# A change to a kernel

A Trainium2 kernel in raw Bass. Each change is traced through the code before it is run; then its result is given, and at the end why.

## The inputs

From the reference program:

~~~python
kernel_name = 'mk_flamingo_gated_d1_seqx_r8_8a0301'
~~~

The reference program's inputs, by name, type and shape:

~~~text
x: float32 [128, 64, 128]
ctx_1024: float32 [128, 64, 128]
g_xattn: float32 [1]
g_ffn: float32 [1]
L0_xattn_W_q: float32 [128, 128]
L0_xattn_b_q: float32 [128]
L0_xattn_W_k: float32 [128, 128]
L0_xattn_b_k: float32 [128]
L0_xattn_W_v: float32 [128, 128]
L0_xattn_b_v: float32 [128]
L0_xattn_W_o: float32 [128, 128]
L0_xattn_b_o: float32 [128]
L0_ffn_w_red: float32 [128, 16]
L0_ffn_wg: float32 [8, 16]
L0_ffn_W1: float32 [8, 128, 256]
L0_ffn_b1: float32 [8, 256]
L0_ffn_W2: float32 [8, 256, 128]
L0_ffn_b2: float32 [8, 128]
~~~

## The kernel

This version passes the check below. Parts that the changes do not touch are left out, as marked.

~~~python
from contextlib import ExitStack
import concourse.bass as bass
from concourse import mybir
ALU = mybir.AluOpType
ACT = mybir.ActivationFunctionType
F32 = mybir.dt.float32
BF16 = mybir.dt.bfloat16
U32 = mybir.dt.uint32
I32 = mybir.dt.int32
AX_X = mybir.AxisListType.X
P = 128
D = 128
H = 16
# ... lines 14 to 16 left out
N = B * S
CU = 4
CT = CU * P
NC = N // CT
NU = N // P
RT = 4
HI = H // RT
EPS = 1e-5
ISC = float(DK) ** -0.5
NE = 8
# ... lines 27 to 36 left out
LAG1, LAG2, LAGV, LAGO = 4, 10, 11, 12
# ... lines 38 to 42 left out
SLOTS = NU + LAGO
# ... lines 44 to 50 left out
def gated_block(nc, x, ctx_in, g_xattn, g_ffn, W_q, b_q, W_k, b_k, W_v, b_v, W_o, b_o, w_red, wg, W1, b1, W2, b2, out):
    es = ExitStack()
    with es:
        def sb(name, shape, dt=F32):
            return es.enter_context(nc.sbuf_tensor(name, shape, dt))
        def pb(name, shape, dt=F32):
            return es.enter_context(nc.psum_tensor(name, shape, dt))
        def sem(name):
            return es.enter_context(nc.semaphore(name))
# ... lines 60 to 64 left out
        ident = sb("ident", [P, P])
# ... lines 66 to 98 left out
        XR = sb("XR", [P, NU, RW])
        X = XR[:, :, 0:D]
# ... lines 101 to 109 left out
        cT, xwT = sb("cT", [P, CT]), sb("xwT", [P, P])
# ... lines 111 to 114 left out
        Kd = [sb(f"Kd{i}", [P, HI, CT], BF16) for i in range(2)]
        Qd = [sb(f"Qd{i}", [P, 2, CT]) for i in range(3)]
        V = [sb(f"V{i}", [P, CU, H, 32]) for i in range(3)]
        mx = [sb(f"mx{i}", [P, RT, P // RT]) for i in range(2)]
        mS = [sb(f"mS{i}", [P, P], BF16) for i in range(2)]
        MD = [sb(f"MD{i}", [P, 2, P], BF16) for i in range(2)]
        PT = [sb(f"PT{i}", [P, H, S]) for i in range(2)]
        TV = sb("TV", [P, 2 * CU, 32])
        rec = sb("rec", [P, 2 * CU, 2])
        NV = sb("NV", [P, 2 * CU, 2, DK])
        OT = [sb(f"OT{i}", [P, P]) for i in range(2)]
        rank, ebase = sb("rank", [P, NE]), sb("ebase", [P, NE])
        base = [sb(f"base{i}", [P, NE]) for i in range(len(GROUPS))]
        oh = sb("oh", [P, NU, NE], BF16)
        pos = sb("pos", [P, NU], U32)
        gn = max(b - a for a, b in GROUPS)
        ex, ey, ky = (sb(n, [P, gn, NE]) for n in ("ex", "ey", "ky"))
        col = sb("col", [P, 6, gn])
        blank = sb("blank", [P, RW])
        eid, row = sb("eid", [P, NT], I32), sb("row", [P, NT], I32)
        tile_i, tile_no = sb("tile_i", [P, T1], I32), sb("tile_no", [P, T1])
        cmpt = sb("cmpt", [P, T1, NE])
        rowf, rsum = sb("rowf", [P, T1]), sb("rsum", [P, T1])
        tl = sb("tl", [P, 10, NE])
        ti = sb("ti", [P, 2, NE], I32)
        edge = sb("edge", [P, NE + 1])
        bpos = sb("bpos", [P, NE], I32)
        rr = [sb(f"rr{i}", [P, RW]) for i in range(NB)]
        fo = [sb(f"fo{i}", [P, D]) for i in range(NB)]
        fx = [sb(f"fx{i}", [P, D]) for i in range(2)]
        fxT = [sb(f"fxT{i}", [P, P]) for i in range(2)]
        w1s = [sb(f"w1s{i}", [P, HID]) for i in range(2)]
# ... lines 147 to 153 stand in the diff
        we_in, bp_out, bs_in, w1_in, w1_ok = (sem(n) for n in ("we_in", "bp_out", "bs_in", "w1_in", "w1_ok"))
        ident_ok, const_ok, zero_v, zero_p = sem("ident_ok"), sem("const_ok"), sem("zero_v"), sem("zero_p")
        pstep, one_ok = sem("pstep"), sem("one_ok")
        hsel_ok, vden_ok, perm_ok, brow_ok, bvb_ok, sel_ok = (sem(n) for n in ("hsel_ok", "vden_ok", "perm_ok", "brow_ok", "bvb_ok", "sel_ok"))
        bcol_ps, b16_ok, tg_ok, bvo_ps, tgbo_ok = (sem(n) for n in ("bcol_ps", "b16_ok", "tg_ok", "bvo_ps", "tgbo_ok"))
        nrm_ok, wgn_ok, wgn_ps, wsum_ok, wgT_ok, wc_ps, wc_ok = (
            sem(n) for n in ("nrm_ok", "wgn_ok", "wgn_ps", "wsum_ok", "wgT_ok", "wc_ps", "wc_ok"))
        bhl_ok = sem("bhl_ok")
        chain = sem("chain")
        st_ok, mv_ok, ve_ok, rstd_ok, xn_ok, xb_ok = (
            sem(n) for n in ("st_ok", "mv_ok", "ve_ok", "rstd_ok", "xn_ok", "xb_ok"))
        xT_ps, cT_ps, xT_sb, cT_sb = (sem(n) for n in ("xT_ps", "cT_ps", "xT_sb", "cT_sb"))
        q_ps, k_ps, v_ps = (sem(n) for n in ("q_ps", "k_ps", "v_ps"))
        qb_ok, qf_ok, kb_ok, kT_ok, v_ok = (sem(n) for n in ("qb_ok", "qf_ok", "kb_ok", "kT_ok", "v_ok"))
        kd_in = [sem(f"kd_in{i}") for i in range(2)]
# ... lines 169 to 175 stand in the diff
            sem(n) for n in ("gsq_ok", "gve_ok", "g_pay", "xw_ps", "xwT_ok", "xwt_ps", "lgx_ok"))
        wt_ps, wt_ok, woc_ps, wox_ok, std_ok, peak_ok, lead_ok = (
            sem(n) for n in ("wt_ps", "wt_ok", "woc_ps", "wox_ok", "std_ok", "peak_ok", "lead_ok"))
        diff_ok, ex_ok, oh_ok, cnt_ps, cnt_rd, pos_ok, gate_ok = (
            sem(n) for n in ("diff_ok", "ex_ok", "oh_ok", "cnt_ps", "cnt_rd", "pos_ok", "gate_ok"))
        rec_out, rec_late, fill_out, blank_out = (sem(n) for n in ("rec_out", "rec_late", "fill_out", "blank_out"))
        eid_ok, row_ok, bpos_ok = sem("eid_ok"), sem("row_ok"), sem("bpos_ok")
        r_in = [sem(f"r_in{i}") for i in range(NB)]
        scat = [sem(f"scat{i}") for i in range(NB)]
        f_xn, f_tr, f_xT, f_h, f_w, f_gT, f_o, f_out = (
            sem(n) for n in ("f_xn", "f_tr", "f_xT", "f_h", "f_w", "f_gT", "f_o", "f_out"))
        NQK, NWI, NWE = 4, 9, 1 + NE
        def pv_turn(k):
            return k - LAGV + 1
        def block_of(t, b):
            return slice(32 * t, 32 * t + 32), slice(S * b, S * b + S)
        def tokens(n, b):
            u = n % CU
            return slice(P * u + S * b, P * u + S * b + S)
        peak_at, lead_at, pick_at, count_at, place_at, gate_at = (
            {route_slots(g)[i]: g for g in range(LAST)} for i in range(6))
        gate_done_at = {k + (g < LAST - 1): g for k, g in gate_at.items()}
        sends = {8: (0, 4), 9: (3, 1), 10: (3, 1), 11: (3, 1), 12: (3, 1), 13: (3, 1), 14: (3, 1), 15: (8, 0), 16: (4, 4),
                 17: (4, 4), 18: (1, 7)}
        last_count = m0[:, 2 * P:2 * P + (GROUPS[LAST][1] - GROUPS[LAST][0] + 1) * NE]
        def first_of_four(i):
            return (i if i < T1 else i - T1) % 4 == 0
        def four(i):
# ... lines 204 to 206 left out
        def _(sp):
# ... lines 208 to 246 left out
            def next_loads(s):
                if s + 2 < NC:
                    sp.wait_ge(cT_ps, s + 1)
                    load_c(s + 2)
                if s + 3 < NC:
# ... lines 252 to 254 left out
            for s in range(NC):
# ... lines 256 to 260 left out
                else:
                    sp.wait_ge(s1_ps, CU * (s - 1))
                for i in range(HI):
                    sp.dma_start(Kd[s % 2][i::HI, i, :], kb[i::HI, :]).then_inc(kd_in[s % 2], 16)
# ... lines 265 to 267 left out
                else:
                    sp.wait_ge(s2_ps, CU * (s - 2))
                for i in range(HI):
                    sp.dma_start(Qd[s % 3][i::HI, i // 2, :], Qf[i::HI, :]).then_inc(qd_in[s % 3], 16)
# ... lines 272 to 296 left out
            sp.wait_ge(rec_late, 16 * (NU - EARLY))
# ... lines 298 to 303 left out
        def _(pool):
            nc.gpsimd.memset(one[:, :], 1.0).then_inc(one_ok, 1)
            nc.gpsimd.memset(mhalf[:, :], -0.5)
            nc.gpsimd.memset(ident[:, :], 0.0).then_inc(pstep, 1)
            pool.wait_ge(pstep, 1)
            nc.gpsimd.affine_select(out=ident[:, :], in_=ident[:, :], compare_op=ALU.not_equal, fill=1.0, base=0,
                                    pattern=[[-1, P]], channel_multiplier=1).then_inc(ident_ok, 1)
            def deviation(c):
# ... lines 312 to 318 left out
                if c >= 3:
                    pool.wait_ge(lgx_ok, c - 2)
# ... lines 321 to 366 left out
            def constants():
# ... lines 368 to 377 left out
                nc.gpsimd.iota(pos[:, :].bitcast(I32), pattern=[[P, NU]], base=0, channel_multiplier=1).then_inc(pstep, 1)
# ... lines 379 to 387 left out
            def spread(c):
                pool.wait_ge(mS_ok, c + 1)
                if c == 0:
                    pool.wait_ge(imask_ok, 1)
                if c >= 2:
                    pool.wait_ge(s2_ps, CU * (c - 1))
                nc.gpsimd.tensor_tensor(MD[c % 2][:, :, :],
                                        mS[c % 2][:, :].rearrange("p (o t) -> p o t", o=1).to_broadcast([P, 2, P]),
                                        imask[:, :].rearrange("p (i o) -> p i o", o=1).to_broadcast([P, 2, P]),
                                        ALU.mult).then_inc(md_ok, 1)
            sent = 0
            for s in range(NC + 4):
                if 2 <= s < NC + 2:
# ... lines 401 to 404 left out
                if 2 <= s + 1 < NC:
# ... lines 406 to 423 left out
        def _(act):
# ... lines 425 to 429 left out
            nc.scalar.activation(warm[:, :], one[:, :], ACT.Copy)
            act.wait_ge(qk_in, 16 * NQK)
            def permuted(w, wp):
                nc.scalar.activation(wp[:, :].rearrange("p (t d i) -> p t d i", t=RT, d=DK),
                                     w[:, :].rearrange("p (t i d) -> p t d i", t=RT, d=DK), ACT.Copy).then_inc(perm_ok, 1)
            def permuted_biases():
                for i in range(2):
                    b_ = nc.scalar.activation(browp[:, i, :].rearrange("o (t d i) -> o t d i", t=RT, d=DK),
                                              brow[:, i, :].rearrange("o (t i d) -> o t d i", t=RT, d=DK), ACT.Copy)
                b_.then_inc(brow_ok, 1)
            permuted(wk, wkp)
            def bias_columns():
                act.wait_ge(bcol_ps, 1)
                nc.scalar.mul(b16[:, 0:1], m2[:, 0:1], ISC)
                nc.scalar.activation(b16[:, 1:2], m2[:, 1:2], ACT.Copy).then_inc(b16_ok, 1)
                act.wait_ge(b16_ok, 1)
                act.wait_ge(par_ok, 1)
                nc.scalar.activation(bkp[:, :], par[:, :], ACT.Copy, scale=b16[:, 1:2]).then_inc(bkp_ok, 1)
                act.wait_ge(bkp_ok, 1)
            def gate_exp(g):
                m = GROUPS[g][1] - GROUPS[g][0]
                act.wait_ge(diff_ok, g + 1)
                nc.scalar.activation(ey[:, 0:m, :], ex[:, 0:m, :], ACT.Exp).then_inc(ex_ok, 1)
            def gate_tanh(g):
                m = GROUPS[g][1] - GROUPS[g][0]
                act.wait_ge(diff_ok, g + 1)
                nc.scalar.activation(ey[:, 0:m, :], ex[:, 0:m, :], ACT.Tanh, scale=0.5).then_inc(ex_ok, 1)
            def squares(n):
# ... lines 458 to 463 left out
                nc.scalar.activation(dev2[:, :], X[:, n, :], ACT.Square, bias=XR[:, n, R_MEAN:R_MEAN + 1], scale=-1.0,
                                     accum_out=gsq[c % 2][:, u:u + 1]).then_inc(gsq_ok, 1)
            def reduced_weights():
                act.wait_ge(wgn_ps, 1)
                nc.scalar.activation(wredT[:, :], m2[0:GD, 0:P], ACT.Copy, accum_out=wmean[:, 0:1]).then_inc(wsum_ok, 1)
                act.wait_ge(wsum_ok, 1)
                nc.scalar.mul(wmean[:, 1:2], wmean[:, 0:1], -1.0 / D).then_inc(wsum_ok, 1)
                nc.scalar.activation(wgT[:, :], m2[0:GD, P:P + NE], ACT.Copy).then_inc(wgT_ok, 1)
                act.wait_ge(wsum_ok, 2)
                nc.scalar.activation(wredT[:, :], m2[0:GD, 0:P], ACT.Identity, bias=wmean[:, 1:2]).then_inc(wgT_ok, 1)
            def gate_weights_end():
                act.wait_ge(wc_ps, 1)
                nc.scalar.activation(wc[:, 0:NE], m2[:, 0:NE], ACT.Copy).then_inc(wc_ok, 1)
            def turned_weights():
                act.wait_ge(wt_ps, 1)
                nc.scalar.activation(wt[:, :, :].rearrange("p a c -> p (a c)"), pv[:, P:3 * P], ACT.Copy).then_inc(wt_ok, 1)
            def output_logits():
                act.wait_ge(woc_ps, 1)
                nc.scalar.activation(clog[:, :], pv[:, NX:2 * NX], ACT.Copy)
                nc.scalar.activation(wox[:, D:DX], pv[:, 0:NX], ACT.Copy).then_inc(wox_ok, 1)
            def turned_context(s):
                act.wait_ge(cT_ps, s + 1)
                if s >= 1:
                    act.wait_ge(v_ps, s)
                nc.scalar.activation(cT[:, :], m1[:, :], ACT.Copy).then_inc(cT_sb, 1)
            def keys(s):
                act.wait_ge(k_ps, s + 1)
                if s >= 1:
                    act.wait_ge(kd_in[(s - 1) % 2], 16 * HI * ((s - 1) // 2 + 1))
                nc.scalar.activation(kb[:, :], m1[:, :], ACT.Identity, bias=b16[:, 1:2]).then_inc(kb_ok, 1)
            def keys_turned(s):
                if s >= 3:
                    act.wait_ge(s2_ps, CU * (s - 2))
                for p in range(2):
                    i = nc.scalar.activation(kT[s % 3][:, :, :, p, :], m1[:, :].rearrange("r (u b k) -> r u b k", u=CU, b=2),
                                             ACT.Identity, bias=bkp[:, p:p + 1], scale=par[:, p:p + 1])
                i.then_inc(kT_ok, 1)
            def f_turned(k):
                act.wait_ge(f_tr, k + 1)
                if k >= 2:
                    act.wait_ge(f_h, k - 1)
                nc.scalar.activation(fxT[k % 2][:, :], sc[:, k % 2, 0:P], ACT.Copy).then_inc(f_xT, 1)
            def f_gelu(i):
                act.wait_ge(f_h, i + 1)
                if i >= 2:
                    act.wait_ge(f_o, i - 1)
                nc.scalar.activation(fgT[i % 2][:, :, :].rearrange("p m t -> p (m t)"), sc[:, 2 + i % 2, 0:HID],
                                     ACT.Gelu).then_inc(f_gT, 1)
            for k in range(SLOTS):
                s, j = k // CU, k % CU
# ... lines 514 to 526 stand in the diff
                    turned_context(0)
                    permuted(wq, wqp)
                    permuted_biases()
                    bias_columns()
                    keys(0)
                if j == 0 and s < NC:
                    act.wait_ge(xT_ps, s + 1)
                    if s >= 2:
                        act.wait_ge(xw_ps, s - 1)
                    nc.scalar.activation(xT[s % 2][:, :], m0[:, :], ACT.Copy).then_inc(xT_sb, 1)
                if k == 0:
                    keys_turned(0)
                    act.wait_ge(w_in, 16 * NWI)
                    nc.scalar.activation(tg[:, :], gx[:, :], ACT.Tanh)
                    nc.scalar.activation(tgf[:, :], gf[:, :], ACT.Tanh).then_inc(tg_ok, 1)
                if j == 0 and 1 <= s < NC:
                    turned_context(s)
                if j == 1 and 1 <= s < NC:
                    keys(s)
                    keys_turned(s)
                if j == 2 and s < NC:
                    act.wait_ge(q_ps, s + 1)
                    if s >= 2:
                        act.wait_ge(s1_ps, CU * (s - 1))
                    nc.scalar.activation(qb[s % 2][:, :], m0[:, :], ACT.Identity, bias=b16[:, 0:1], scale=ISC).then_inc(qb_ok, 1)
                    if s >= 1:
                        act.wait_ge(qd_in[(s - 1) % 3], 16 * HI * ((s - 1) // 3 + 1))
                    nc.scalar.activation(Qf[:, :], m0[:, :], ACT.Identity, bias=b16[:, 0:1], scale=ISC).then_inc(qf_ok, 1)
                if j == 3 and s < NC:
                    act.wait_ge(v_ps, s + 1)
                    if s < 3:
                        act.wait_ge(zero_p, s + 1)
                    else:
                        act.wait_ge(pv_ps, pv_turn(CU * (s - 3) + CU - 1 + LAGV))
                    for p in range(2):
                        r = slice(S * p, S * p + S)
# ... lines 563 to 578 stand in the diff
                    turned_weights()
                if k == 10:
                    output_logits()
                if k - LAGO - 1 >= 0:
                    squares(k - LAGO - 1)
                if k in gate_at:
                    gate_exp(gate_at[k])
                if k == SLOTS - 3:
                    nc.scalar.activation(warm[:, :], one[:, :], ACT.Gelu)
                if k >= SLOTS - 2:
                    f_turned(k - SLOTS + 2)
                if k == SLOTS - 1:
                    f_gelu(0)
            for k in range(2, NT + 1):
                if k < NT:
                    f_turned(k)
                if k == 2:
                    squares(NU - 1)
                f_gelu(k - 1)
                if k == 7:
                    gate_tanh(LAST)
        @block.vector
        def _(dve):
            vc = [0]
            def link(i):
                vc[0] += 1
                i.then_inc(chain, 1)
                dve.wait_ge(chain, vc[0])
            link(nc.vector.memset(hsel[:, :], 0.0))
# ... lines 608 to 611 left out
            nc.vector.tensor_reduce(par[:, :], ident[:, :].rearrange("p (a l) -> p l a", l=2), AX_X, ALU.add).then_inc(par_ok, 1)
            nc.vector.memset(mx[0][:, :, :], 0.0)
            nc.vector.memset(mx[1][:, :, :], 0.0)
# ... lines 615 to 660 left out
            nc.vector.tensor_reduce(nrm[:, 0:1], wg2[:, :], AX_X, ALU.add).then_inc(nrm_ok, 1)
            nc.vector.memset(Qd[1][:, :, :], 0.0).then_inc(zero_v, 1)
            norm(1)
            def bias_row():
                dve.wait_ge(bvo_ps, 1)
                link(nc.vector.tensor_tensor(tgbo[:, :], m2[:, 128:128 + D], bo[:, :], ALU.add))
                dve.wait_ge(tg_ok, 1)
                link(nc.vector.tensor_scalar(tgbo[:, :], tgbo[:, :], tg[:, 0:1], None, ALU.mult))
                link(nc.vector.tensor_reduce(bmean[:, 0:1], tgbo[:, :], AX_X, ALU.add))
                nc.vector.tensor_scalar_mul(bmean[:, 1:2], bmean[:, 0:1], 1.0 / D).then_inc(tgbo_ok, 1)
            def make_masks():
                with nc.allow_low_precision("zeros and ones"):
                    nc.vector.tensor_reduce(imask[:, :], ident[:, :].rearrange("p (a i l) -> p i a l", i=2, l=2),
                                            mybir.AxisListType.XY, ALU.add).then_inc(imask_ok, 1)
                link(nc.vector.tensor_reduce(usum[:, :].rearrange("p (a o) -> p a o", o=1),
                                             ident[:, :].rearrange("p (t a i) -> p a t i", t=RT, i=HI),
                                             mybir.AxisListType.XY, ALU.add))
                dve.wait_ge(par_ok, 1)
                link(nc.vector.tensor_tensor(upar[:, :, :], usum[:, 0:CU].rearrange("p (u o) -> p u o", o=1).to_broadcast([P, CU, 2]),
                                             par[:, :].rearrange("p (o l) -> p o l", o=1).to_broadcast([P, CU, 2]), ALU.mult))
                nc.vector.tensor_copy(usel[:, :, :, :].rearrange("p u l k -> p (u l) k"),
                                      upar[:, :, :].rearrange("p u (l o) -> p (u l) o", o=1).to_broadcast([P, 2 * CU, S])
                                      ).then_inc(sel_ok, 1)
            def v_sums(i):
                dve.wait_ge(hsel_ok, 1)
                dve.wait_ge(zero_p, i + 1)
                nc.vector.tensor_copy(V[i][:, :, :, 2 * DK:2 * DK + 2].rearrange("p u h r -> p (u h) r"),
                                      hsel[:, :].rearrange("p (o l) -> p o l", o=1).to_broadcast([P, CU * H, 2])
                                      ).then_inc(vden_ok, 1)
            def gate_weights():
                dve.wait_ge(nrm_ok, 2)
                link(nc.vector.tensor_scalar_max(nrm[:, 2:3], nrm[:, 1:2], 1e-4))
                link(nc.vector.reciprocal(nrm[:, 0:1], nrm[:, 2:3]))
# ... lines 694 to 703 stand in the diff
                dve.wait_ge(we_in, 16)
                link(nc.vector.tensor_copy(bhl[:, 0, :], bw[:, :]))
                link(nc.vector.tensor_tensor(br[:, 0, :], bw[:, :], bhl[:, 0, :], ALU.subtract))
                link(nc.vector.tensor_copy(bhl[:, 1, :], br[:, 0, :]))
                link(nc.vector.tensor_tensor(br[:, 1, :], br[:, 0, :], bhl[:, 1, :], ALU.subtract))
                nc.vector.tensor_copy(bhl[:, 2, :], br[:, 1, :]).then_inc(bhl_ok, 1)
            def wide(ap, m):
                return ap.rearrange("p (u o) -> p u o", o=1).to_broadcast([P, m, NE])
            def per_expert(ap, m):
                return ap.rearrange("p (o e) -> p o e", o=1).to_broadcast([P, m, NE])
            def route_peak(g):
                f, l = GROUPS[g]
                m = l - f
                e_, c_ = ex[:, 0:m, :], col[:, :, 0:m]
                dve.wait_ge(x1_ok, l)
                link(nc.vector.tensor_tensor(e_, XR[:, f:l, D:D + NE], per_expert(clog[:, 0:NE], m), ALU.add))
                nc.vector.tensor_reduce(c_[:, 0], e_, AX_X, ALU.max).then_inc(peak_ok, 1)
            def route_lead(g):
                m = GROUPS[g][1] - GROUPS[g][0]
                e_, k_, c_ = ex[:, 0:m, :], ky[:, 0:m, :], col[:, :, 0:m]
                dve.wait_ge(peak_ok, g + 1)
                link(nc.vector.tensor_tensor(e_, e_, wide(c_[:, 0], m), ALU.subtract))
                nc.vector.scalar_tensor_tensor(out=k_, in0=e_, scalar=0.0, in1=per_expert(rank[:, :], m), op0=ALU.is_equal,
                                               op1=ALU.mult).then_inc(lead_ok, 1)
            def route_pick(g):
                f, l = GROUPS[g]
                m = l - f
                k_, c_ = ky[:, 0:m, :], col[:, :, 0:m]
                dve.wait_ge(lead_ok, g + 1)
                link(nc.vector.tensor_reduce(c_[:, 1], k_, AX_X, ALU.max))
# ... lines 734 to 741 left out
            def route_place(g):
# ... lines 743 to 747 left out
                with nc.allow_low_precision("whole numbers"):
                    nc.vector.tensor_reduce(pos[:, f:l], k_, AX_X, ALU.add).then_inc(pos_ok, 1)
                dve.wait_ge(g_pay, l // CU)
                nc.vector.tensor_tensor(e_, e_, XR[:, f:l, R_RSTD:R_RSTD + 1].to_broadcast([P, m, NE]), ALU.mult).then_inc(diff_ok, 1)
            def route_gate(g):
# ... lines 753 to 761 left out
                link(nc.vector.tensor_reduce(c_[:, 3], ey[:, 0:m, :], AX_X, ALU.add))
# ... lines 763 to 774 left out
            def tile_experts(first, count, ends):
# ... lines 776 to 779 left out
                link(nc.vector.tensor_reduce(rsum[:, 0:count], cm, AX_X, ALU.add))
                nc.vector.tensor_scalar_min(eid[:, first:first + count], rsum[:, 0:count], float(NE - 1)).then_inc(eid_ok, 1)
            def tile_rows(first, count, jumps, shift):
# ... lines 783 to 787 left out
                link(nc.vector.tensor_reduce(rsum[:, 0:count], cm, AX_X, ALU.add))
# ... lines 789 to 827 left out
                    tile_experts(T1, T2, tl[:, 8, :])
                if part == 6:
                    tile_rows(T1, T2, tl[:, 9, :], tl[:, 4, 0:1])
            def f_norm(i):
                q, p = i % NB, i % 2
                dve.wait_ge(r_in[q], 16 * (i // NB) + 16)
                if i >= 2:
                    dve.wait_ge(f_tr, i - 1)
                nc.vector.tensor_scalar(fx[p][:, 0:D - 1], rr[q][:, 0:D - 1], rr[q][:, R_MEAN:R_MEAN + 1], rr[q][:, R_RSTD:R_RSTD + 1],
                                        ALU.subtract, ALU.mult).then_inc(f_xn, 1)
            e_of = {}
            def f_weights(i):
                if first_of_four(i):
                    dve.wait_ge(eid_ok, 1 if i < T1 else 2)
                    e_of.update(zip(four(i), nc.values_load_multi_w_load_instructions(
                        eid[0:1, four(i).start:four(i).stop], (mybir.EngineType.DVE,), min_val=0, max_val=NE - 1,
                        skip_runtime_bounds_check_because="a count of experts, cut at the last one")[1]))
                if i == 0:
                    dve.wait_ge(bs_in, 32)
                if i >= 2:
                    dve.wait_ge(f_h, i - 1)
                nc.vector.tensor_copy(w1s[i % 2][:, :], w1[:, bass.ds(e_of.pop(i), 1), :].rearrange("p o h -> p (o h)")
                                      ).then_inc(f_w, 1)
            for k in range(SLOTS):
                s, j = k // CU, k % CU
                n = k - LAG1
                if 0 <= n < NU:
                    c, u = n // CU, n % CU
# ... lines 856 to 869 stand in the diff
                    dve.wait_ge(xb_ok, n // CU + 1)
                    dve.wait_ge(lgx_ok, n // CU + 1)
                    nc.vector.scalar_tensor_tensor(out=XR[:, n, 0:DX], in0=pv[:, 2 * P:2 * P + DX], scalar=tg[:, 0:1], in1=XR[:, n, 0:DX],
                                                   op0=ALU.mult, op1=ALU.add).then_inc(x1_ok, 1)
                n = k - LAGV
                if 0 <= n < NU:
                    dve.wait_ge(tv_ok, n + 1)
                    nc.vector.reciprocal(rec[:, :, :], TV[:, :, 2 * DK:2 * DK + 2]).then_inc(rec_ok, 1)
                if 2 * CU <= k + 6 < NU:
                    stat_sum(k + 6)
                if 0 <= n < NU:
                    dve.wait_ge(rec_ok, n + 1)
                    nc.vector.tensor_tensor(NV[:, :, :, :], TV[:, :, 0:2 * DK].rearrange("p a (l d) -> p a l d", l=2),
                                            rec[:, :, :].rearrange("p a (l o) -> p a l o", o=1).to_broadcast([P, 2 * CU, 2, DK]),
                                            ALU.mult).then_inc(nv_ok, 1)
                if 2 * CU <= k + 7 < NU:
                    stat(k + 7)
# ... lines 887 to 894 stand in the diff
                if k == 2:
                    bias_row()
                if 5 <= k < 7:
                    i = nc.vector.memset(Qd[2][:, k - 5, :], 0.0)
                    if k == 6:
                        i.then_inc(zero_v, 1)
                if k == 10:
                    split_biases()
                if k in (3, 4, 7):
                    v_sums((3, 4, 7).index(k))
                if k in gate_done_at:
                    route_gate(gate_done_at[k])
                if k in peak_at:
                    route_peak(peak_at[k])
                if k in lead_at:
                    route_lead(lead_at[k])
                if k in pick_at:
                    route_pick(pick_at[k])
                if k in count_at:
                    route_count(count_at[k], m0)
                if k in place_at:
                    route_place(place_at[k])
                listed = route_slots(LISTED)[3]
                for part, at in enumerate((listed, listed + 1, listed + 5, listed + 6, listed + 7)):
                    if k == at:
                        whole_tiles(part)
                if k in (SLOTS - 4, SLOTS - 3):
                    f_weights(k - SLOTS + 4)
                if k >= SLOTS - 3:
                    f_norm(k - SLOTS + 3)
            def f_end(i):
# ... lines 926 to 929 left out
                nc.vector.scalar_tensor_tensor(out=fo[q][:, :], in0=(m0, m1)[i % 2][:, 0:D], scalar=rr[q][:, R_GATE:R_GATE + 1],
# ... lines 931 to 951 left out
        def _(pe):
            def setup_attention():
                pe.wait_ge(brow_ok, 1)
                pe.wait_ge(pstep, 1)
                for g in range(2):
                    i = nc.tensor.matmul(m2[:, g:g + 1], browp[0:1, g, :], one[0:1, 0:1], start=True, stop=True)
                i.then_inc(bcol_ps, 1)
            def setup_out():
                pe.wait_ge(bvb_ok, 1)
                pe.wait_ge(b16_ok, 1)
                nc.tensor.matmul(m2[:, 128:128 + D], bvb[:, :], wox[:, 0:D], start=True, stop=True).then_inc(bvo_ps, 1)
            def setup_gate():
                pe.wait_ge(w_in, 16 * NWI)
                pe.wait_ge(tgbo_ok, 1)
                nc.tensor.transpose(m2[0:GD, 0:P], wred[:, :], ident[:, :])
                pe.wait_ge(wgn_ok, 1)
                nc.tensor.transpose(m2[0:GD, P:P + NE], wgn[:, :], ident[0:NE, 0:NE]).then_inc(wgn_ps, 1)
            def setup_turn():
                nc.tensor.transpose(pv[:, P:2 * P], wox[:, 0:D], ident[:, :])
                nc.tensor.transpose(pv[:, 2 * P:3 * P], tgbo[:, :], ident[:, :]).then_inc(wt_ps, 1)
            def setup_logits():
                pe.wait_ge(wt_ok, 1)
                pe.wait_ge(wc_ok, 1)
                for a in range(2):
                    i = nc.tensor.matmul(pv[:, NX * a:NX * a + NX], wt[:, a, :], wc[:, 0:NX], start=True, stop=True,
                                         skip_group_check=True)
                i.then_inc(woc_ps, 1)
            def setup_gate_end():
                pe.wait_ge(wgT_ok, 2)
                nc.tensor.matmul(m2[:, 0:NE], wredT[:, :], wgT[:, :], start=True, stop=True).then_inc(wc_ps, 1)
            def scores2(n):
                c, u = n // CU, n % CU
                for t in range(RT):
                    r = slice(32 * t, 32 * t + 32)
                    nc.tensor.matmul(sc[:, t, 256:512].rearrange("p (b i q) -> p i b q", b=2, i=2),
                                     usel[r, u, :, :].rearrange("r l k -> r (l k)"),
                                     MD[c % 2][r, :, :].rearrange("r i (b q) -> r i b q", b=2),
                                     start=True, stop=False, skip_group_check=True)
                for b in range(2):
                    for t in range(RT):
                        r = slice(32 * t, 32 * t + 32)
                        m = nc.tensor.matmul(sc[:, t, 256 + P * b:256 + P * b + P].rearrange("p (i q) -> p i q", i=2),
# ... lines 994 to 1009 stand in the diff
                    if n % CU == 0:
                        pe.wait_ge(qb_ok, c + 1)
# ... lines 1012 to 1020 stand in the diff
                        pe.wait_ge(md_ok, c + 1)
                        pe.wait_ge(kT_ok, c + 1)
                        pe.wait_ge(qd_in[c % 3], 16 * HI * (c // 3 + 1))
                    if n == 0:
                        pe.wait_ge(sel_ok, 1)
# ... lines 1026 to 1032 stand in the diff
                m = l - f
                pe.wait_ge(oh_ok, g + 1)
                nc.tensor.matmul(o[:, 0:m * NE], tri[:, :], oh[:, f:l, :].rearrange("p u e -> p (u e)"), start=True, stop=False,
                                 skip_group_check=True)
                for u in range(m):
                    i = nc.tensor.matmul(o[:, (u + 1) * NE:(m + 1) * NE].rearrange("p (w e) -> p w e", e=NE), ones[:, :],
                                         oh[:, f + u:f + u + 1, :].to_broadcast([P, m - u, NE]), start=False, stop=(u == m - 1),
                                         skip_group_check=True)
                i.then_inc(cnt_ps, 1)
            def values(k):
                n, no = k - LAGV, k - LAGO
                if k == LAGV:
                    pe.wait_ge(vden_ok, 3)
                    pe.wait_ge(wox_ok, 1)
                if no >= 1:
                    pe.wait_ge(x1_ok, min(no, NU))
                last = None
                if 0 <= n < NU:
                    c, u = n // CU, n % CU
                    pe.wait_ge(pt_ok, n + 1)
                    if u == 0:
                        pe.wait_ge(v_ok, c + 1)
                    if n >= 1:
                        pe.wait_ge(tv_ok, n)
                    vf = V[c % 3][:, :, :, :].rearrange("p u h r -> p (u h r)")
                    for i in range(2):
                        for b in range(2):
                            for t in range(RT):
                                at = 32 * (H * u + 8 * b + 2 * t + i)
                                last = nc.tensor.matmul(
                                    pv[32 * t:32 * t + 32, P * b:P * b + P].rearrange("p (h i q) -> p i h q", h=2, i=2)[:, i],
                                    vf[:, at:at + 32], PT[n % 2][:, HI * t + 2 * b + i, :].rearrange("p (h q) -> p h q", h=2),
                                    start=True, stop=True, skip_group_check=True)
                if 0 <= no < NU:
                    pe.wait_ge(ot_ok, no + 1)
                    last = nc.tensor.matmul(pv[:, 2 * P:2 * P + DX], OT[no % 2][:, :], wox[:, :], start=True, stop=True,
                                            skip_group_check=True)
                if last is not None:
                    last.then_inc(pv_ps, 1)
            def x_logits(c):
                pe.wait_ge(xT_sb, c + 1)
# ... lines 1074 to 1079 stand in the diff
                i.then_inc(xw_ps, 1)
            def context(s):
                pe.wait_ge(c_in[s % 2], 16 * (s // 2 + 1))
                if s >= 1:
                    pe.wait_ge(v_ok, s)
                for u in range(CU):
                    i = nc.tensor.transpose(m1[:, P * u:P * u + P], C[s % 2][:, u, :], ident[:, :])
                i.then_inc(cT_ps, 1)
            def keys(s):
                pe.wait_ge(cT_sb, s + 1)
                if s == 0:
                    pe.wait_ge(perm_ok, 1)
                nc.tensor.matmul(m1[:, :], wkp[:, :], cT[:, :], start=True, stop=True).then_inc(k_ps, 1)
            def f_rows(k):
                pe.wait_ge(f_xn, k + 1)
                nc.tensor.transpose(sc[:, k % 2, 0:P], fx[k % 2][:, :], ident[:, :]).then_inc(f_tr, 1)
            def f_hidden(k):
                p = k % 2
                pe.wait_ge(f_xT, k + 1)
                pe.wait_ge(f_w, k + 1)
                for m in range(HH):
                    i = nc.tensor.matmul(sc[:, 2 + p, P * m:P * m + P],
                                         w1s[p][:, P * m:P * m + P],
                                         fxT[p][:, :], start=True, stop=True, skip_group_check=True)
                i.then_inc(f_h, 1)
# ... lines 1105 to 1110 stand in the diff
                    f_hidden(0)
                    f_rows(1)
                values(k)
                if k == SLOTS - 2:
# ... lines 1115 to 1120 stand in the diff
                        keys(0)
                        setup_attention()
                    pe.wait_ge(xn_ok, s + 1)
                    if s >= 1:
                        pe.wait_ge(qf_ok, s)
                    for u in range(CU):
                        i = nc.tensor.transpose(m0[:, P * u:P * u + P], xn[:, u, :], ident[:, :])
# ... lines 1128 to 1139 stand in the diff
                    pe.wait_ge(xT_sb, s + 1)
                    if s == 0:
                        pe.wait_ge(perm_ok, 2)
                    if k - 1 in count_at:
                        pe.wait_ge(cnt_rd, count_at[k - 1] + 1)
                    nc.tensor.matmul(m0[:, :], wqp[:, :], xT[s % 2][:, :], start=True, stop=True).then_inc(q_ps, 1)
                if j == 3 and s < NC:
                    pe.wait_ge(kb_ok, s + 1)
                    pe.wait_ge(kT_ok, s + 1)
                    for u in range(CU):
                        for b in range(2):
                            for p in range(2):
                                i = nc.tensor.matmul(m1[S * p:S * p + S, D * u + S * b:D * u + S * b + S],
                                                     cT[:, P * u + S * b:P * u + S * b + S], wv[:, p, :], start=True, stop=True,
                                                     skip_group_check=True)
                    i.then_inc(v_ps, 1)
                if k == 2:
                    setup_out()
                if k == 4:
                    setup_gate()
                if k == 5:
                    setup_turn()
                if k == 6:
                    setup_gate_end()
                if k == 8:
                    setup_logits()
                if k in count_at:
                    pe.wait_ge(xT_sb, min(s + 1, NC))
                    pe.wait_ge(qf_ok, min(s, NC))
                    count(count_at[k], m0)
# ... lines 1170 to 1176 left out
            def f_back(k):
# ... lines 1178 to 1182 left out
                o = (m0, m1)[p][:, 0:D]
# ... lines 1184 to 1224 left out
~~~

## The check

Each version is built for the chip and then run in the instruction-level simulator with its race detector on. The run must end, and the outputs must be finite and agree with the reference within bounds. A version can fail by a data race, a semaphore race, a deadlock, NaN or inf, wrong values, a read of memory that it has not written, or a refusal by the build. The simulator fills memory that was never written with NaN and refuses most reads of bytes that still belong to an earlier tile.

## Change 1, to the kernel above

~~~diff
--- before.py
+++ after.py
@@ -147,7 +147,9 @@
         fgT = [sb(f"fgT{i}", [P, HH, P]) for i in range(2)]
         sc = pb("sc", [P, RT, 512])
         pv = pb("pv", [P, 512])
-        m0, m1, m2 = (pb(n, [P, 512]) for n in ("m0", "m1", "m2"))
+        m0, m1 = (pb(n, [P, 512]) for n in ("m0", "m1"))
+        hi = pb("hi", [P, 2, 256])
+        m2, m2x = sc[:, 2, 0:256], sc[:, 3, 0:P]
         x_in = [sem(f"x_in{i}") for i in range(3)]
         c_in = [sem(f"c_in{i}") for i in range(2)]
         qk_in, w_in = sem("qk_in"), sem("w_in")
@@ -169,7 +171,8 @@
         qd_in = [sem(f"qd_in{i}") for i in range(3)]
         md_ok = sem("md_ok")
         imask_ok, par_ok, bkp_ok = sem("imask_ok"), sem("par_ok"), sem("bkp_ok")
-        s1_ps, mxa_ok, mx_ok, mT_ps, mS_ok, s2_ps, pt_ok = (sem(n) for n in ("s1_ps", "mxa_ok", "mx_ok", "mT_ps", "mS_ok", "s2_ps", "pt_ok"))
+        s1_ps, mxa_ok, mx_ok, mT_ps, mS_ok, s2_ps, pth_ok, pt_ok, s1h_ps = (
+            sem(n) for n in ("s1_ps", "mxa_ok", "mx_ok", "mT_ps", "mS_ok", "s2_ps", "pth_ok", "pt_ok", "s1h_ps"))
         pv_ps, tv_ok, rec_ok, nv_ok, ot_ok, x1_ok = (
             sem(n) for n in ("pv_ps", "tv_ok", "rec_ok", "nv_ok", "ot_ok", "x1_ok"))
         gsq_ok, gve_ok, g_pay, xw_ps, xwT_ok, xwt_ps, lgx_ok = (
@@ -514,13 +517,22 @@
                 n = k - LAG2
                 if 0 <= n < NU:
                     act.wait_ge(s2_ps, n + 1)
-                    act.wait_ge(mxa_ok, min(k - LAG1 + 1, NU))
                     if n >= 2:
                         act.wait_ge(pv_ps, pv_turn(n - 2 + LAGV))
                     pt = PT[n % 2][:, :, :].rearrange("p (t i) q -> p t (i q)", t=RT)
-                    nc.scalar.activation(pt[:, 0:2], sc[:, 0:2, 256:512], ACT.Exp)
-                    act.wait_ge(mx_ok, min(k - LAG1 + 1, NU))
-                    nc.scalar.activation(pt[:, 2:4], sc[:, 2:4, 256:512], ACT.Exp).then_inc(pt_ok, 1)
+                    nc.scalar.activation(pt[:, 2:4], sc[:, 2:4, 256:512], ACT.Exp).then_inc(pth_ok, 1)
+                    act.wait_ge(mxa_ok, min(k - LAG1 + 1, NU))
+                    nc.scalar.activation(pt[:, 0:2], sc[:, 0:2, 256:512], ACT.Exp).then_inc(pt_ok, 1)
+                if j == 0 and 2 <= s < NC + 2:
+                    act.wait_ge(mT_ps, s - 1)
+                    if s >= 4:
+                        act.wait_ge(md_ok, s - 3)
+                    nc.scalar.activation(mS[s % 2][:, :], m2[:, 0:P], ACT.Copy, scale=-1.0).then_inc(mS_ok, 1)
+                if j == 3 and 1 <= s < NC + 1:
+                    act.wait_ge(xw_ps, s)
+                    if s >= 2:
+                        act.wait_ge(xwt_ps, s - 1)
+                    nc.scalar.activation(xwT[:, :], m2[:, P:2 * P], ACT.Copy).then_inc(xwT_ok, 1)
                 if k == 7:
                     gate_weights_end()
                 if k == 0:
@@ -563,16 +575,6 @@
                         i = nc.scalar.activation(V[s % 3][r, :, :, DK * p:DK * p + DK].rearrange("p u h d -> p (u h) d"),
                                                  m1[r, :].rearrange("p (a d) -> p a d", d=DK), ACT.Copy)
                     i.then_inc(v_ok, 1)
-                if j == 0 and 2 <= s < NC + 2:
-                    act.wait_ge(mT_ps, s - 1)
-                    if s >= 4:
-                        act.wait_ge(md_ok, s - 3)
-                    nc.scalar.activation(mS[s % 2][:, :], m2[:, 0:P], ACT.Copy, scale=-1.0).then_inc(mS_ok, 1)
-                if j == 3 and 1 <= s < NC + 1:
-                    act.wait_ge(xw_ps, s)
-                    if s >= 2:
-                        act.wait_ge(xwt_ps, s - 1)
-                    nc.scalar.activation(xwT[:, :], m2[:, P:2 * P], ACT.Copy).then_inc(xwT_ok, 1)
                 if k == 5:
                     reduced_weights()
                 if k == 6:
@@ -694,10 +696,11 @@
                 nc.vector.tensor_scalar(wgn[:, :], wgs[:, :], nrm[:, 0:1], None, ALU.mult).then_inc(wgn_ok, 1)
             def x_logits(c):
                 dve.wait_ge(xwt_ps, c + 1)
-                dve.wait_ge(mS_ok, c + 1)
+                if CU * (c + 2) >= LAG2:
+                    dve.wait_ge(pth_ok, CU * (c + 2) - LAG2 + 1)
                 dve.wait_ge(std_ok, c + 1)
                 nc.vector.tensor_tensor(XR[:, CU * c:CU * c + CU, D:D + NE],
-                                        m2[:, 2 * P:3 * P].rearrange("p (u r) -> p u r", u=CU)[:, :, 0:NE],
+                                        m2x.rearrange("p (u r) -> p u r", u=CU)[:, :, 0:NE],
                                         std[c % 3][:, :].rearrange("p (u o) -> p u o", o=1).to_broadcast([P, CU, NE]),
                                         ALU.mult).then_inc(lgx_ok, 1)
             def split_biases():
@@ -856,14 +859,15 @@
                     dve.wait_ge(s1_ps, n + 1)
                     if c >= 2 and u == 0:
                         dve.wait_ge(mT_ps, c - 1)
-                    for t, done in ((0, mxa_ok), (2, mx_ok)):
+                    for t, src, done in ((0, sc[:, 0:2, 0:256], mxa_ok), (2, hi[:, :, :], mx_ok)):
                         nc.vector.tensor_reduce(mx[c % 2][:, t:t + 2, HI * u:HI * u + HI],
-                                                sc[:, t:t + 2, 0:256].rearrange("p t (i k) -> p t i k", i=HI),
-                                                AX_X, ALU.max).then_inc(done, 1)
+                                                src.rearrange("p t (i k) -> p t i k", i=HI), AX_X, ALU.max).then_inc(done, 1)
                 n = k - LAGV
                 if 0 <= n < NU:
                     dve.wait_ge(pv_ps, pv_turn(k))
                     nc.vector.transpose(TV[:, :, :].rearrange("p a r -> p (a r)"), pv[:, 0:2 * P]).then_inc(tv_ok, 1)
+                if j == 0 and 2 <= s < NC + 2:
+                    x_logits(s - 2)
                 n = k - LAGO
                 if 0 <= n < NU:
                     dve.wait_ge(pv_ps, pv_turn(k))
@@ -887,8 +891,6 @@
                 if 0 <= n < NU:
                     dve.wait_ge(nv_ok, n + 1)
                     nc.vector.transpose(OT[n % 2][:, :], NV[:, :, :, :].rearrange("p a l d -> p (a l d)")).then_inc(ot_ok, 1)
-                if j == 1 and 2 <= s < NC + 2:
-                    x_logits(s - 2)
                 if k == 1:
                     gate_weights()
                     make_masks()
@@ -994,16 +996,17 @@
                                              kT[c % 3][r, u, b, :, :].rearrange("r l k -> r (l k)"),
                                              Qd[c % 3][r, :, tokens(n, b)], start=False, stop=True, skip_group_check=True)
                 m.then_inc(s2_ps, 1)
-            def scores1(n):
+            def scores1(n, tiles):
                 c = n // CU
-                for t in range(RT):
+                for t in tiles:
                     for b in range(2):
                         r, o = block_of(t, b)
-                        m = nc.tensor.matmul(sc[o, t, 0:256].rearrange("p (i k) -> p i k", i=HI),
+                        to = sc[o, t, 0:256] if t < 2 else hi[o, t - 2, :]
+                        m = nc.tensor.matmul(to.rearrange("p (i k) -> p i k", i=HI),
                                              qb[c % 2][r, tokens(n, b)], Kd[c % 2][r, :, tokens(n, b)],
                                              start=True, stop=True, skip_group_check=True)
-                m.then_inc(s1_ps, 1)
-            def peaks(k):
+                return m
+            def peaks_first(k):
                 n = k - LAG1
                 if 0 <= n < NU:
                     c = n // CU
@@ -1012,9 +1015,17 @@
                         pe.wait_ge(kd_in[c % 2], 16 * HI * (c // 2 + 1))
                     if n:
                         pe.wait_ge(mx_ok, n)
-                    scores1(n)
+                    scores1(n, (2,)).then_inc(s1h_ps, 1)
+            def peaks(k):
+                n = k - LAG1
+                if 0 <= n < NU:
+                    if k < LAG2:
+                        pe.wait_ge(s1h_ps, n + 1)
+                        if n:
+                            pe.wait_ge(mxa_ok, n)
+                    scores1(n, (0, 1, 3)).then_inc(s1_ps, 1)
             def scores(k):
-                n = k - LAG2
+                n, s, j = k - LAG2, k // CU, k % CU
                 if 0 <= n < NU:
                     c = n // CU
                     if n % CU == 0:
@@ -1026,7 +1037,12 @@
                         pe.wait_ge(wc_ok, 1)
                     else:
                         pe.wait_ge(pt_ok, n)
-                    pe.wait_ge(mx_ok, min(k - LAG1, NU))
+                    if j == 1 or n == 0:
+                        pe.wait_ge(mS_ok, s - 1)
+                        pe.wait_ge(lgx_ok, s - 1)
+                    if j == 0:
+                        pe.wait_ge(xwT_ok, min(s - 1, NC))
+                    pe.wait_ge(mxa_ok, min(k - LAG1, NU))
                     scores2(n)
             def count(g, o):
                 f, l = GROUPS[g]
@@ -1074,6 +1090,8 @@
                 pe.wait_ge(wc_ok, 1)
                 if c >= 1:
                     pe.wait_ge(lgx_ok, c)
+                if CU * c + 2 * CU - 1 >= LAG2:
+                    pe.wait_ge(pth_ok, CU * c + 2 * CU - LAG2)
                 for u in range(CU):
                     i = nc.tensor.matmul(m2[32 * u:32 * u + 32, P:2 * P], wc[:, :], xT[c % 2][:, P * u:P * u + P],
                                          start=True, stop=True, skip_group_check=True)
@@ -1105,6 +1123,7 @@
             pe.wait_ge(ident_ok, 1)
             for k in range(SLOTS):
                 s, j = k // CU, k % CU
+                peaks_first(k)
                 scores(k)
                 peaks(k)
                 if k == SLOTS - 1:
@@ -1115,6 +1134,14 @@
                     f_rows(0)
                 if j == 3 and 1 <= s < NC + 1:
                     x_logits(s - 1)
+                if j == 0 and 2 <= s < NC + 2:
+                    pe.wait_ge(xwT_ok, s - 1)
+                    if k >= LAG2:
+                        pe.wait_ge(pth_ok, k - LAG2 + 1)
+                    nc.tensor.transpose(m2x, xwT[:, :], ident[:, :]).then_inc(xwt_ps, 1)
+                    pe.wait_ge(mx_ok, CU * (s - 1))
+                    nc.tensor.transpose(m2[:, 0:P], mx[s % 2][:, :, :].rearrange("p t r -> p (t r)"),
+                                        ident[:, :]).then_inc(mT_ps, 1)
                 if j == 0 and s < NC:
                     if s == 0:
                         context(0)
@@ -1128,12 +1155,6 @@
                     i.then_inc(xT_ps, 1)
                     if s >= 1:
                         context(s)
-                if j == 0 and 2 <= s < NC + 2:
-                    pe.wait_ge(xwT_ok, s - 1)
-                    nc.tensor.transpose(m2[:, 2 * P:3 * P], xwT[:, :], ident[:, :]).then_inc(xwt_ps, 1)
-                    pe.wait_ge(mx_ok, CU * (s - 1))
-                    nc.tensor.transpose(m2[:, 0:P], mx[s % 2][:, :, :].rearrange("p t r -> p (t r)"),
-                                        ident[:, :]).then_inc(mT_ps, 1)
                 if j == 1 and 1 <= s < NC:
                     keys(s)
                 if j == 2 and s < NC:
~~~

### Trace

1. Hunks in order.
 - PSUM: `m2` as a bank of its own goes. `hi = pb("hi", [P, 2, 256])` is one 2 KiB bank. `m2` becomes `sc[:, 2, 0:256]` and `m2x` becomes `sc[:, 3, 0:P]`.
 - Semaphores: `pth_ok` and `s1h_ps` replace nothing, and `mx_ok` stays.
 - ACT: Exp of tiles 2:4 comes first (inc `pth_ok`), then 0:2. The `mS` and `xwT` copies move from after `v_ok` to directly before `if k == 7: gate_weights_end()`.
 - DVE: `x_logits` waits `pth_ok` in place of `mS_ok`, reads `m2x`, and moves from j==1 to j==0. The max of tiles 2 and 3 reads `hi`.
 - PE: `scores1` is split by tiles, and `peaks_first` is added. `scores` gains waits on `mS_ok`, `lgx_ok` and `xwT_ok`. `x_logits` waits `pth_ok`. The two j==0 transposes move ahead of the xn transposes, and `xwT` is turned into `m2x`.

2. PSUM space. Before: 4 banks for `sc`, then `pv`, `m0`, `m1`, `m2`, which is 8. After: 4 + `pv` + `m0` + `m1` + `hi` is also 8. Each `hi` output has 256 fp32 columns, inside one bank. All surviving slices of `m2` end at column 256 (`m2[:, 128:128 + D]`, `m2[:, P:2 * P]`). The 2P:3P slice is renamed everywhere it is printed. Space and bounds hold.

3. Can Exp of banks 2 and 3 meet a PE write into `m2`? A middle trip is s=4. `x_logits(3)` on PE runs at k=19 and waits `pth_ok` ≥ 12+8-10 = 10, which is n=9, the Exp of that same slot. At k=20 the transposes wait `pth_ok` ≥ 11, again the same slot's Exp. The DVE read of `m2x` waits `pth_ok` ≥ 4*5-10+1 = 11. At k=21 `scores` waits `mS_ok` and `lgx_ok` ≥ 4, so both readers have finished before scores2 writes banks 2 and 3. At j==0 `xwT_ok` ≥ min(s-1, NC) covers the j==3 copy. These bank orders close.

4. Can tiles 2 and 3 of `scores1`, on different row tiles, collide in bank `hi`? The Trainium skill's PSUM page says different row tiles must not write one bank at the same time. For k = 4..9 `pe.wait_ge(s1h_ps, n + 1)` separates them. For k ≥ 10 no such wait exists, but all of scores2 stands between, including matmuls on row tile 2 over all columns and then row tile 3, and the tensor-engine page has matmuls start and finish in program order. That makes an overlap improbable, though no semaphore states it. Left as a minor doubt.

5. The ACT move, at its first trip. The `xwT` copy has `if j == 3 and 1 <= s < NC + 1: act.wait_ge(xw_ps, s)`, first reached at k=7 (s=1, j=3), needing `xw_ps` ≥ 1. What produces that first increment? PE `x_logits(0)`, called at k=7, ends in `i.then_inc(xw_ps, 1)`. Before its matmuls it has an unconditional `pe.wait_ge(wc_ok, 1)`.

6. Who raises `wc_ok`? The printed producer is `gate_weights_end()` on ACT: `nc.scalar.activation(wc[:, 0:NE], m2[:, 0:NE], ACT.Copy).then_inc(wc_ok, 1)`. It is called under `if k == 7:`. In the old order that call preceded the `xwT` block, so ACT raised `wc_ok` and only then waited for `xw_ps`. In the new order the `xwT` block stands above it in the same slot.
 - ACT, k=7: stopped at `xw_ps` ≥ 1, with `gate_weights_end` behind it in the queue.
 - PE, k=7: stopped in `x_logits(0)` at `wc_ok` ≥ 1, before the matmul that raises `xw_ps`.
 ACT waits on PE and PE on ACT, each in program order. Could PE have passed earlier? `x_logits(0)` is called only at j == 3, s == 1, and no printed line raises `wc_ok` elsewhere. `wc_ps` comes from `setup_gate_end` at k=6, so the copy's input is ready, but its instruction is never reached.

7. Is anything before k=7 able to stop the run sooner? `peaks_first` at k=4 waits `qb_ok` and `kd_in`. At k=5 it waits `mx_ok` ≥ 1, raised by DVE in slot 4 after `s1_ps` ≥ 1. That is fed by `peaks(4)`, which needs `s1h_ps` ≥ 1 from the t=2 matmul. No cycle there. The setup uses of `m2` (k = 0..6) share bank 2 only with each other, since scores2 begins at k=10 and the max no longer uses tile 2 of `sc`.

8. The last trip of the new wait in `scores`. `if j == 1 or n == 0: pe.wait_ge(mS_ok, s - 1)` carries no cap. The last n is NU-1, at k = 4NC+9, so j=1, s=NC+2 and the wait asks for NC+1. `mS_ok` is raised for `2 <= s < NC + 2`, that is NC times; `lgx_ok` is likewise raised NC times. The sibling line uses `min(s - 1, NC)`, this one does not. So even a run that passed k=7 would stop here at the latest, before the last unit's scores2.

9. Moved DVE `x_logits(s-2)` at j==0: it waits `xwt_ps` ≥ s-1, raised by PE in the same slot after `values(k)`, and `pth_ok` from ACT in that slot. PE's `values(k)` needs `x1_ok` only from earlier slots, and at j==0 `scores` needs nothing from this DVE call. No third cycle.

10. Weighing. The k=7 crossing of `xw_ps` and `wc_ok` is certain on every schedule and is met first; the uncapped `mS_ok` and `lgx_ok` waits at k=NU+9 are a second certain stop. The doubt in step 4 concerns only k ≥ 10, which the run should never reach. The forecast is a deadlock in slot 7.

Verdict before the run: it deadlocks (chance of passing: 2 in 100).

### Result

The version deadlocked.

~~~text
DeadlockException: Deadlock detected!
simulate(): machine quiescent with 25 timeline(s) still parked — deadlock:
  Core 0: ACT waits for PE, PE waits for ACT.
  Core 0: ACT is stuck at I-1978 (Activation, kernel.py:535): xw_ps (Sem183) is 0 and must be >= 1. PE I-6372 (Matmult, kernel.py:1096) would add 1, but comes 3 instructions after I-6369, where PE is stuck; 15 more instructions would add to it.
  Core 0: PE is stuck at I-6369 (Matmult, kernel.py:1096): wc_ok (Sem135) is 0 and must be >= 1. ACT I-1980 (Activation, kernel.py:479) would add 1, but comes 1 instruction after I-1978, wh
~~~

## Trying a fix

Steps 5 and 6 found this: ACT I-1978 wants `xw_ps` 1, PE I-6369 wants `wc_ok` 1, and ACT I-1980 stands behind I-1978; the message is cut there. `gate_weights_end()` must precede the `xwT` copy. Step 8's uncapped waits need `min(s - 1, NC)` too.

~~~diff
--- before.py
+++ after.py
@@ -529,4 +529,6 @@
                         act.wait_ge(md_ok, s - 3)
                     nc.scalar.activation(mS[s % 2][:, :], m2[:, 0:P], ACT.Copy, scale=-1.0).then_inc(mS_ok, 1)
+                if k == 7:
+                    gate_weights_end()
                 if j == 3 and 1 <= s < NC + 1:
                     act.wait_ge(xw_ps, s)
@@ -534,6 +536,4 @@
                         act.wait_ge(xwt_ps, s - 1)
                     nc.scalar.activation(xwT[:, :], m2[:, P:2 * P], ACT.Copy).then_inc(xwT_ok, 1)
-                if k == 7:
-                    gate_weights_end()
                 if k == 0:
                     turned_context(0)
@@ -1039,6 +1039,6 @@
                         pe.wait_ge(pt_ok, n)
                     if j == 1 or n == 0:
-                        pe.wait_ge(mS_ok, s - 1)
-                        pe.wait_ge(lgx_ok, s - 1)
+                        pe.wait_ge(mS_ok, min(s - 1, NC))
+                        pe.wait_ge(lgx_ok, min(s - 1, NC))
                     if j == 0:
                         pe.wait_ge(xwT_ok, min(s - 1, NC))
~~~

At k=7 the copy into `wc` needs only `wc_ps`, raised by PE in slot 6, so `wc_ok` frees `x_logits(0)` and then `xw_ps` frees ACT. At k=NU+9 the capped waits ask for NC, the full count of both semaphores. No new tile or increment is added. The remaining risks are the `hi` writes of row tiles 2 and 3 from k=10 on, separated only by scores2, and readers of `m2` in left-out lines. Chance of passing: 84 in 100.

The patched version failed with a data race.

~~~text
PsumBankConflict: PSUM bank conflict (core 0): PE WRITE(hi) and the earlier PE WRITE(hi) both use PSUM bank 7, partitions 0-31, and nothing orders them: the earlier instruction is PE instruction #126 and engine PE is only synchronized with PE instructions through #124. PSUM collision: two Tensor Engine matmuls from different row tiles (stationary operands at SBUF partitions 64 and 96, tiling mode 32x64) write the same PSUM bank quadrant (partitions 0-63 and 0-63) without ordering. The PE array runs different row tiles of one tiling mode concurrently; on trn2 this is NRT error 1004 (PSUM_COLLISION) at 4 or more fp32 columns per matmul and silently wrong sums at 1-2 columns. Order the two with a semaphore wait, or put them on different banks. (neuron-cc's scheduler fences such pairs, in a pass concourse does not run; Tile serializes the accesses to each PSUM bank.)
[cut]
~~~

### A second try, on top of the first

The first fault is gone; the run shows another that it hid, step 4's doubt. Two PE writes of `hi`, from SBUF partitions 64 and 96, meet in bank 7 unordered. Those are tile 2, written by `peaks_first`, and tile 3, written by `peaks` through `scores1(n, (0, 1, 3))`. For k=4..9 the wait for `s1h_ps` orders them. The line `if k < LAG2:` drops it from k=10 on, where the detector does not count scores2 between them as order. That this is slot 10 is likely, from the message's #126 and #124. A repair needs a wait on `s1h_ps` in every slot. In the next slot's `peaks_first`, `mx_ok` already orders tile 3 before tile 2. Scores2 and `scores1` keep one row tile per bank of `sc`. The message is marked cut.

~~~diff
--- before.py
+++ after.py
@@ -1020,8 +1020,7 @@
                 n = k - LAG1
                 if 0 <= n < NU:
-                    if k < LAG2:
-                        pe.wait_ge(s1h_ps, n + 1)
-                        if n:
-                            pe.wait_ge(mxa_ok, n)
+                    pe.wait_ge(s1h_ps, n + 1)
+                    if k < LAG2 and n:
+                        pe.wait_ge(mxa_ok, n)
                     scores1(n, (0, 1, 3)).then_inc(s1_ps, 1)
             def scores(k):
~~~

Each slot with 0 <= n < NU raises `s1h_ps` once on tile 2's last matmul, before `peaks` waits for n+1, so the count is reached and no deadlock is added. The wait orders both `hi` writes of tile 2 before tile 3. The `mxa_ok` wait keeps its range, since `scores` makes it from k=10. The capped waits at the end are still unproved by a run, as are the left-out readers of `m2`. Chance of passing: 85 in 100.

The patched version passed the check.

The pass bears out all three repairs together: the moved call, the caps and the wait. No run tested the caps alone, and the patched version was not run on a chip. The unconditional `s1h_ps` wait orders the two writes of `hi`, but from k=10 on it also holds back tiles 0 and 1, which write other banks. Placed just before tile 3, it would order the pair as well and leave tiles 0 and 1 free of it. The first try's "separated only by scores2" is also inexact: tiles 0 and 1 of `scores1` stand between the two writes too, and in the detector they order them no more than scores2 does. "A repair needs a wait on `s1h_ps`" is too narrow: any wait before tile 3 that covers tile 2's completion would do.

## Why change 1 failed

Two rules decide the case. The first comes from the code and the first message: each queue stops at an unmet wait, so an increment behind it cannot fire. Before the change, `gate_weights_end()` stood ahead of the `xwT` block, and that order protected the pair. The Trainium skill's PSUM page calls the ScalarE queue strict FIFO, and its TensorE page keeps matmuls in program order, so a chip would hang too (not run).

The second comes from the second message and the PSUM page: two matmuls from different row tiles of one tiling mode may not write one bank × quadrant without a completion wait or an explicit drain between them. Program order is no such wait, however many matmuls stand between. Before the change, tile `t` of `scores1` wrote bank `t` of `sc`, so different row tiles of it never shared a bank. Packing tiles 2 and 3 into `hi` took that protection away, and the wait under `if k < LAG2:` restored it for k = 4..9 only.

The trace in hindsight. Steps 5 and 6 decided the first stop, in slot 7.

Step 4 named the second fault but set it aside as "a minor doubt". Its "improbable" rests on program order, which the check does not accept as ordering between row tiles. Once slot 7 was mended, the next run stopped on exactly this pair.

Step 2 is false in "All surviving slices of `m2` end at column 256": `m2[:, 0:P]` ends at 128, and 256 is only the furthest end. The bounds still hold.

Step 8 recounts correctly: k = 4NC+9 gives s = NC+2, so the wait asks for NC+1 while `mS_ok` and `lgx_ok` are each raised NC times. No run reached that stop uncapped, because the caps went in with the first try. The patched version has both capped with `min(s - 1, NC)`.

To carry over. When a block with a semaphore wait moves up within an engine's loop body, list the increments it now precedes on that queue, one-time setup calls such as `if k == 7` included, and check whether the producer of the awaited semaphore needs one of them. When matmuls of different row tiles of one tiling mode write the same quadrant of one PSUM bank, require a completion wait or an explicit drain between them in every slot that makes both writes, and from one slot to the next, and do not count the matmuls between them as order.
